# A change to a kernel

A Trainium2 kernel in raw Bass. Each change is traced through the code before it is run; then its result is given, and at the end why.

## The inputs

From the reference program:

~~~python
kernel_name = 'mk_macaron_d2_jaxref_r8_bd8a76'
~~~

The reference program's inputs, by name, type and shape:

~~~text
L0_attn_x: float32 [4, 1024, 128]
L0_attn_Wq: float32 [128, 128]
L0_attn_bq: float32 [128]
L0_attn_Wk: float32 [128, 128]
L0_attn_bk: float32 [128]
L0_attn_Wv: float32 [128, 128]
L0_attn_bv: float32 [128]
L0_attn_Wo: float32 [128, 128]
L0_attn_bo: float32 [128]
L0_attn_W1: float32 [128, 512]
L0_attn_b1: float32 [512]
L0_attn_W2: float32 [512, 128]
L0_attn_b2: float32 [128]
L0_attn_g1: float32 [128]
L0_attn_beta1: float32 [128]
L0_attn_g2: float32 [128]
L0_attn_beta2: float32 [128]
L0_ffn_w_gate: float32 [352, 128]
L0_ffn_w_up: float32 [352, 128]
L0_ffn_w_down: float32 [128, 352]
L1_attn_W_kv: float32 [128, 32]
L1_attn_g_kv: float32 [32]
L1_attn_W_kdec: float32 [32, 128]
L1_attn_W_vdec: float32 [32, 128]
L1_attn_W_q: float32 [128, 64]
L1_attn_W_qdec: float32 [64, 128]
L1_attn_W_krope: float32 [128, 512]
L1_attn_W_qrope: float32 [64, 512]
L1_attn_W_o: float32 [128, 128]
L1_ffn_W: float32 [128, 128]
L1_ffn_b: float32 [128]
L1_ffn_lora_down: float32 [4, 100]
L1_ffn_lora_up: float32 [50, 4]
L1_ffn_down_aux: float32 [100, 128]
L1_ffn_up_aux: float32 [128, 50]
~~~

## The kernel

This version passes the check below. Parts that the changes do not touch are left out, as marked.

~~~python
from contextlib import ExitStack
import numpy as np
import concourse.bass as bass
from concourse import mybir
F32 = mybir.dt.float32
BF16 = mybir.dt.bfloat16
U32 = mybir.dt.uint32
ALU = mybir.AluOpType
ACT = mybir.ActivationFunctionType
AX = mybir.AxisListType
P = 128
B = 4
S = 1024
D = 128
TB = S // P
NT = B * TB
H = 16
HG = 4
NG = H // HG
G = B * NG
V9 = 9
FI = 352
# ... lines 23 to 25 left out
BANK = 512
R2 = 40
FREE = 1
# ... lines 29 to 34 left out
class Attention:
    def __init__(self, name, dims, products, causal):
# ... lines 37 to 40 left out
        self.rows = [dims * len(c) for c in products]
        self.find_depth = 96 if self.rows[0] < 96 else self.rows[0]
        self.rowmax = max(self.find_depth, self.rows[-1])
# ... lines 44 to 56 left out
def build(nc, t):
    ctx = ExitStack()
    with ctx:
# ... lines 60 to 62 left out
        def sem(name):
            stage_sems.append(nc.alloc_semaphore(name=name))
            return stage_sems[-1]
# ... lines 66 to 78 left out
        xs = sb("xs", [P, NT, D])
# ... lines 80 to 83 left out
        stats = sb("stats", [P, NT, 6])
        moments = sb("moments", [P, NT, 2])
        var_eps = sb("var_eps", [P, NT])
        minus_half = sb("minus_half", [P, NT])
        rstd = sb("rstd", [P, NT])
        shift = sb("shift", [P, NT])
        rstd2 = sb("rstd2", [P, NT])
        shift2 = sb("shift2", [P, NT])
        weff = sb("weff", [P, D])
        lora_half_b = sb("lora_half_b", [P, D])
        big = ctx.enter_context(nc.psum_tensor("banks", [P, 8, BANK], F32))
# ... lines 95 to 102 left out
        def free(e, *sems):
            for s in sems:
                e.sem_inc(s, FREE)
# ... lines 106 to 119 left out
        with nc.sbuf_tensor("ones_row", [3, HG * S], BF16) as ones_row, nc.Block() as block:
# ... lines 121 to 129 left out
            def _(pool):
# ... lines 131 to 133 left out
                nc.gpsimd.memset(minus_half[:], -0.5).then_inc(iota_done, 1)
                nc.gpsimd.memset(ones_row[:], 1.0).then_inc(iota_done, 1)
                pool.wait_ge(iota_done, 5)
                nc.gpsimd.affine_select(out=ident[:], in_=ident[:], compare_op=ALU.not_equal, fill=1.0, base=0,
                                        pattern=[[-1, P]], channel_multiplier=1).then_inc(const_done, 1)
                nc.gpsimd.affine_select(out=mask_kq[:], in_=mask_kq[:], compare_op=ALU.is_ge, fill=NEG, base=0,
                                        pattern=[[1, P]], channel_multiplier=-1).then_inc(const_done, 1)
                nc.gpsimd.affine_select(out=mask_qk[:], in_=mask_qk[:], compare_op=ALU.is_ge, fill=NEG, base=0,
                                        pattern=[[-1, P]], channel_multiplier=1).then_inc(const_done, 1)
                pool.wait_ge(const_done, 3)
                nc.gpsimd.tensor_copy(ident_bf[:], ident[:]).then_inc(started, 1)
        def layer_stats(src, eps, second_eps=None, loads=()):
            ph = phase()
            moments_ready = sem(ph + "moments_ready")
            bn_done = sem(ph + "bn_done")
            eps_done = sem(ph + "eps_done")
            pow_done = sem(ph + "pow_done")
            chain_done = sem(ph + "stat_chain")
            weights_in = sem(ph + "weights_in")
            with nc.Block() as block:
                @block.sync
                def _(sp):
                    for dst, source in loads:
                        sp.dma_start(dst, source).then_inc(weights_in, 16)
                    if loads:
# ... lines 159 to 172 stand in the diff
                    chain.n = 1
                    if second_eps is not None:
                        chain(nc.vector.tensor_tensor(rstd2[:], rstd[:], rstd[:], ALU.mult))
# ... lines 176 to 191 stand in the diff
            ub = u.rearrange("p (n k) -> p n k", k=FB)
            chain(nc.vector.tensor_reduce(amax, blocks, AX.X, ALU.max, apply_absolute_value=True))
            chain(nc.vector.tensor_scalar(amax, amax, 1.0 / 6.0, 1e-12, ALU.mult, ALU.max))
            chain(nc.vector.reciprocal(inv, amax))
            chain(nc.vector.tensor_scalar(inv, inv, TIES_DOWN, None, ALU.mult))
            chain(nc.vector.tensor_tensor(ub, blocks, inv.unsqueeze(2).to_broadcast([P, n, FB]), ALU.mult))
            chain(nc.vector.tensor_scalar(e.bitcast(U32), u.bitcast(U32), EXPONENT, None, ALU.bitwise_and))
            chain(nc.vector.tensor_scalar(e, e, 1.0, HALF_STEP, ALU.max, ALU.mult))
            chain(nc.vector.tensor_tensor(u, u, e, ALU.add))
            chain(nc.vector.tensor_tensor(u, u, e, ALU.subtract))
            if finish:
                chain(nc.vector.tensor_tensor(blocks, ub, amax.unsqueeze(2).to_broadcast([P, n, FB]), ALU.mult))
        STEPS = 10
        NW = 2 * NF * D + FI
        gu_t = sb("gu_t", [P, 2 * FI])
        down_t = sb("down_t", [P, NF, D])
        with ExitStack() as local:
            def lb(name, shape, dt=F32):
                return local.enter_context(nc.sbuf_tensor(name, shape, dt))
            w4 = lb("w4", [P, NW])
            w4_u = lb("w4_u", [P, NW])
            w4_e = lb("w4_e", [P, NW])
            w4_max = lb("w4_max", [P, NW // FB])
# ... lines 215 to 231 left out
            with nc.Block() as block:
                @block.sync
                def _(sp):
                    sp.wait_ge(w4_clear, 1)
                    for k, name in enumerate(("w_gate", "w_up")):
                        for f in range(NF):
                            rows = min(P, FI - f * P)
                            c = (k * NF + f) * D
                            sp.dma_start(w4[0:rows, c:c + D], t[name][f * P:f * P + rows, :]).then_inc(w4_loaded, 16)
# ... lines 241 to 246 left out
                def _(dve):
# ... lines 248 to 263 left out
                    nc.vector.tensor_tensor(weff[:], big[:, 5, 0:D], lora_w[:], ALU.add).then_inc(lora_copied, 1)
# ... lines 265 to 267 left out
                def _(pe):
                    pe.wait_ge(w4_chain, STEPS)
                    pe.wait_ge(started, 1)
                    for k in range(2):
                        for f in range(NF):
                            rows = min(P, FI - f * P)
                            c = (k * NF + f) * D
                            nc.tensor.transpose(big[:, k, f * P:f * P + rows], w4[0:rows, c:c + D],
                                                ident[0:rows, 0:rows])
                    for f in range(NF):
                        rows = min(P, FI - f * P)
                        c = 2 * NF * D + f * P
                        last = nc.tensor.transpose(big[0:rows, 2, f * D:(f + 1) * D], w4[:, c:c + rows], ident[:])
# ... lines 281 to 291 left out
        NC = NT // CT
# ... lines 293 to 302 left out
        def fp4_ffn():
            layer_stats(xs, LN_EPS)
            ph = phase()
            with ExitStack() as local:
# ... lines 307 to 340 left out
                with nc.Block() as block:
                    @block.scalar
                    def _(act):
                        def layer_norm(c, s):
                            hold(act, z_turned, FREE + (c - 1) if not isinstance(c, int) or c > 1 else FREE)
                            for k in range(CT):
                                tile = c * CT + k
                                nc.scalar.activation(z[:, s, k * D:(k + 1) * D], xs[:, tile, :], ACT.Identity,
                                                     bias=shift[:, bass.ds(tile, 1)],
                                                     scale=rstd[:, bass.ds(tile, 1)]).then_inc(normed, 1)
# ... lines 351 to 370 left out
                        free(act, up_copied)
# ... lines 372 to 386 left out
                    def _(dve):
                        free(dve, x_added)
# ... lines 389 to 392 left out
                        def add(c):
                            hold(dve, down_ready, FREE + c + 1)
                            x4 = xs[:, bass.ds(c * CT, CT), :]
                            nc.vector.scalar_tensor_tensor(x4, bank(DOWN).rearrange("p (t d) -> p t d", d=D), 0.5, x4,
                                                           ALU.mult, ALU.add).then_inc(x_added, 1)
                        quantize_z(0, 0)
                        def step(c, s):
                            if is_chunk(c + 1):
                                quantize_z(c + 1, 1 - s)
                            if is_chunk(c - 2):
                                add(c - 2)
# ... lines 404 to 409 left out
                        add(NC - 2)
                        add(NC - 1)
                    @block.gpsimd
                    def _(pool):
                        free(pool, h_mul, h_quantized)
# ... lines 415 to 434 left out
                    def _(pe):
                        free(pe, z_turned, gu_ready, h_turned, down_ready)
# ... lines 437 to 469 left out
                            for k in range(CT):
                                for f in range(NF):
                                    w = min(P, FI - f * P)
                                    last = nc.tensor.matmul(big[:, DOWN, k * D:(k + 1) * D],
                                                            hid_t[0:w, s, f, k * P:(k + 1) * P], down_t[0:w, f, :],
                                                            start=(f == 0), stop=(f == NF - 1))
                            last.then_inc(down_ready, 1)
                        chunk_steps(pe, step, 1, NC - 3)
        vt = sb("values", [P, G, TB, HG * V9])
        def cut_units(ph, jobs, local):
            def lb(name, shape, dt=F32):
                return local.enter_context(nc.sbuf_tensor(ph + name, shape, dt))
            units = [(job, half) for half in range(2) for job in jobs]
            NU = len(units)
            DEPTH = 4
            assert NU % DEPTH == 0
            rot = lb("rot", [P, 2, 2, BANK])
            whole = lb("whole", [P, DEPTH, BANK])
            rest = lb("rest", [P, DEPTH, BANK])
            parts = lb("parts", [P, DEPTH, 3, BANK], BF16)
            projected = sem(ph + "projected")
            rotated = sem(ph + "rotated")
            whole_done = sem(ph + "whole_done")
# ... lines 493 to 507 stand in the diff
                    pe.wait_ge(started, 1)
                    s2 = n % 2
                    last = nc.tensor.matmul(bank(4 + 2 * s2), job["w"], job["x"](b, half), start=True, stop=True)
                    if job["w_partner"] is not None:
                        last = nc.tensor.matmul(bank(5 + 2 * s2), job["w_partner"], job["x"](b, half), start=True,
                                                stop=True)
                    last.then_inc(projected, 1)
            def second_difference(e, engine, b, n):
# ... lines 516 to 522 stand in the diff
                    if n < NU:
                        job, half = units[n]
                        s, s2 = n % DEPTH, n % 2
                        dve.wait_ge(projected, FREE + b * NU + (n + 1))
                        earlier(dve, rest_done, b, n)
                        if job["w_partner"] is None:
                            nc.vector.tensor_copy(whole[:, s, :], bank(4 + 2 * s2)).then_inc(whole_done, 1)
                        else:
                            for k, (table, bias) in enumerate(zip(job["tables"], job["bias"])):
                                src = bank(4 + 2 * s2 + k)
                                table = table[:, half * BANK:(half + 1) * BANK]
                                if bias is None:
                                    ins = nc.vector.tensor_tensor(rot[:, s2, k, :], src, table, ALU.mult)
                                else:
                                    ins = nc.vector.scalar_tensor_tensor(rot[:, s2, k, :], src, bias, table,
                                                                         ALU.add, ALU.mult)
                                ins.then_inc(rotated, 1)
                            turned += 2
# ... lines 541 to 547 stand in the diff
                    if n < NU:
                        s = n % DEPTH
                        act.wait_ge(whole_done, FREE + b * NU + (n + 1))
                        before = sum(len(job["rows"]) for job, _ in units[s:n:DEPTH])
                        act.wait_ge(parts_out[s], FREE + (b * NS[s] + before) * 16)
                        nc.scalar.copy(parts[:, s, 0, :], whole[:, s, :]).then_inc(part0_done, 1)
                    if n:
                        s = (n - 1) % DEPTH
                        act.wait_ge(rest_done, FREE + b * NU + n)
                        nc.scalar.copy(parts[:, s, 1, :], rest[:, s, :]).then_inc(part1_done, 1)
            def pool_units(pool, b):
                for n in range(NU + 1):
# ... lines 560 to 572 stand in the diff
                    s = n % DEPTH
                    wait_part2(sp, b, n)
                    sp.sem_inc(units_sent, 1)
                    for p0, np_, group, row0 in job["rows"]:
                        dst = job["dram"].rearrange("g p d (j s) -> g p (d j) s", s=S)[
                            bass.ds(b * NG + group, 1), :, row0:row0 + np_, half * BANK:(half + 1) * BANK]
                        sp.dma_start(dst.rearrange("g p r s -> r (g p) s"),
                                     parts[p0:p0 + np_, s, :, :]).then_inc(parts_out[s], 16)
            def run_units():
                with nc.Block() as block:
                    @block.tensor
                    def _(pe):
                        free(pe, projected)
                        with pe.Fori(0, B) as b:
# ... lines 587 to 593 stand in the diff
                    def _(act):
                        with act.Fori(0, B) as b:
# ... lines 596 to 602 stand in the diff
                    def _(sp):
                        free(sp, *parts_out)
                        with sp.Fori(0, B) as b:
                            sp_units(sp, b)
                        for s in range(DEPTH):
                            sp.wait_ge(parts_out[s], FREE + B * NS[s] * 16)
            run_units()
        def batch(x, b):
            return x[:, bass.ds(b, 1), :].rearrange("p b n -> p (b n)")
        def batch_half(x):
            return lambda b, half: x[:, bass.ds(b, 1), half * BANK:(half + 1) * BANK].rearrange("p b n -> p (b n)")
        def values_out(dve, b, s, value_copied, bias=None):
            src = big[:, 4 + 2 * s:6 + 2 * s, :].rearrange("p a (k g j d) -> p (a k) g j d", k=4, g=NG, j=HG)
            for g in range(NG):
                dst = vt[:, bass.ds(b * NG + g, 1), :, :].rearrange("p g k (j e) -> p (g k) j e", j=HG)[:, :, :, 0:8]
                if bias is None:
                    ins = nc.vector.tensor_copy(dst, src[:, :, g])
                else:
                    row = bias[:, g * HG * 8:(g + 1) * HG * 8].rearrange("p (j d) -> p j d", j=HG)
                    ins = nc.vector.tensor_tensor(dst, src[:, :, g], row.unsqueeze(1).to_broadcast([P, TB, HG, 8]),
                                                  ALU.add)
                ins.then_inc(value_copied, 1)
        def first_prepare(ys):
            ph = phase()
            with ExitStack() as local:
# ... lines 628 to 649 left out
                with nc.Block() as block:
                    @block.scalar
                    def _(act):
                        with act.Fori(0, B // 2) as bb:
# ... lines 654 to 660 left out
                            for s in range(2):
                                for k in range(TB):
                                    tile = (bb * 2 + s) * TB + k
                                    nc.scalar.activation(ys[:, tile, :], xs[:, tile, :], ACT.Identity,
                                                         bias=shift[:, bass.ds(tile, 1)],
                                                         scale=rstd[:, bass.ds(tile, 1)]).then_inc(residual_done, 1)
# ... lines 667 to 672 left out
                    def _(pe):
                        free(pe, xn_turned, value_ready)
# ... lines 675 to 691 left out
                    def _(dve):
                        free(dve, value_copied, xn_kept)
# ... lines 694 to 702 left out
                def job(x, i):
                    return dict(w=w["w" + x][:], w_partner=w["w" + x + "_partner"][:],
                                bias=(cols[:, i:i + 1], cols[:, i + 1:i + 2]), tables=(cos, sin),
                                x=batch_half(xn_t), dram=parts_dram["first", x],
                                rows=[(32 * g, 32, g, 0) for g in range(NG)])
                cut_units(ph, [job("k", 2), job("q", 0)], local)
        SLOTS = 3
        def steps(e, step):
            turns = (G - 1) // SLOTS - 1
            step(0, 0, 0)
            with e.Fori(0, turns) as i:
                step(i * SLOTS + 1, 1, i)
                step(i * SLOTS + 2, 2, i)
                step(i * SLOTS + 3, 0, i + 1)
            for g in range(turns * SLOTS + 1, G):
                step(g, g % SLOTS, g // SLOTS)
        def is_group(g):
            return not isinstance(g, int) or 0 <= g < G
        def near(s, t, k):
            return (s + k) % SLOTS, t + (s + k) // SLOTS
        def attention(a):
            ph = phase()
            scale = float(a.dims) ** -0.5
            last_chunk = len(a.rows) - 1
            ROWMAX = a.rowmax
            tiles = [(kt, j, half, max(half * BANK, kt * P if a.causal else 0)) for kt in range(TB)
                     for j in range(HG) for half in range(2) if not a.causal or kt * P < (half + 1) * BANK]
            NS = len(tiles)
            ends = [1 + max(n for n, x in enumerate(tiles) if x[0] == kt) for kt in range(TB)]
# ... lines 732 to 737 stand in the diff
            def find_bank(s, n):
                return (s * NA + n) % RING
            def score_bank(s, n):
                return RING + (s * NS + n) % RING
            OUT = 2 * RING
            with ExitStack() as local:
                def lb(name, shape, dt=F32):
                    return local.enter_context(nc.sbuf_tensor(ph + name, shape, dt))
                qe = [[lb(f"q{c}_{s}", [P, HG, S], BF16) for c in range(len(a.rows))] for s in range(SLOTS)]
                ke = [[lb(f"k{c}_{s}", [P, HG, S], BF16) for c in range(len(a.rows))] for s in range(SLOTS)]
                vs = [lb(f"v{s}", [P, TB, HG, 32]) for s in range(SLOTS)]
                probs = lb("probs", [P, 2, HG, S])
                outs = lb("outs", [P, SLOTS, S])
                maxes = lb("maxes", [P, HG, TB, 2])
                rowmax = lb("rowmax", [P, HG, TB])
# ... lines 753 to 758 stand in the diff
                found = sem(ph + "found")
                rowmax_done = sem(ph + "rowmax_done")
                rowmax_turned = sem(ph + "rowmax_turned")
                rm_chain = sem(ph + "rm_chain")
                rm_cut = sem(ph + "rm_cut")
                rm_out = sem(ph + "rm_out")
                rm_in = [sem(ph + f"rm_in{s}") for s in range(SLOTS)]
                scores_ready = sem(ph + "scores_ready")
                exp_done = sem(ph + "exp_done")
                pv_done = sem(ph + "pv_done")
# ... lines 769 to 775 stand in the diff
                        e.wait_ge(s, g * per + k)
                def load(sp, g, s):
                    for c, products in enumerate(a.products):
                        for n, (pq, pk) in enumerate(products):
                            r = n * a.dims
                            for dst, x, part in ((qe, "q", pq), (ke, "k", pk)):
                                sp.dma_start(dst[s][c][r:r + a.dims, :, :].rearrange("p j s -> p (j s)"),
                                             parts_dram[a.name, x][bass.ds(g, 1), part, :, :].rearrange(
                                                 "g d s -> (g d) s")).then_inc(operands_in[s], 16)
                with nc.Block() as block:
                    @block.sync
                    def _(sp):
                        free(sp, *out_stored)
                        for s in range(SLOTS):
                            sp.wait_ge(cleared[s], CLEARED)
                            if s < 2:
                                load(sp, s, s)
                            sp.dma_start(ke[s][last_chunk][ROWMAX:ROWMAX + 3, :, :].rearrange("p j s -> p (j s)"),
                                         ones_dram).then_inc(ones_in, 16)
                        def send_rowmax(g, s):
                            sp.wait_ge(rm_cut, g + 1)
                            sp.dma_start(rowmax_dram[s], rm_parts[:]).then_inc(rm_out, 16)
                            sp.wait_ge(rm_out, (g + 1) * 16)
                            sp.dma_start(qe[s][last_chunk][ROWMAX:ROWMAX + 3, :, :].rearrange(
                                "p j (t c) -> p (j t) c", c=P),
                                rowmax_dram[s].rearrange("r p c -> p r c")).then_inc(rm_in[s], 16)
                        def send_out(g, s):
                            sp.wait_ge(out_copied, g + 1)
                            for j in range(HG):
                                sp.dma_start(out_dram_g[bass.ds(g, 1), :, j, :].rearrange("g e s -> (g e) s"),
                                             outs[32 * j:32 * j + V9, s, :]).then_inc(out_stored[s], 16)
                        send_rowmax(0, 0)
                        def step(g, s, t):
                            if is_group(g + 2):
                                after(sp, scores_ready, g, NS, 0)
                                load(sp, g + 2, near(s, t, 2)[0])
                            if is_group(g - 1):
                                send_out(g - 1, near(s, t, -1)[0])
                            if is_group(g + 1):
                                send_rowmax(g + 1, near(s, t, 1)[0])
                        steps(sp, step)
                        send_out(G - 1, (G - 1) % SLOTS)
                        for s in range(SLOTS):
                            sp.wait_ge(out_stored[s], FREE + len(range(s, G, SLOTS)) * HG * 16)
                    @block.gpsimd
                    def _(pool):
# ... lines 822 to 830 stand in the diff
                        copy_values(0, 0)
                        def step(g, s, t):
                            if is_group(g + 1):
                                if not isinstance(g, int) or g >= 2:
                                    pool.wait_ge(pv_done, g * TB - TB)
                                copy_values(g + 1, near(s, t, 1)[0])
                        steps(pool, step)
                    def find(pe, g, s, t, n):
                        after(pe, found, g, NA * FOUND, (n + 1 - RING) * FOUND)
                        if n == 0:
                            pe.wait_ge(operands_in[s], (t + 1) * n_loads * 16)
                        if n == RING - 1:
                            after(pe, rm_cut, g, 1, 0)
                        j, qt, half, w = finds[n]
                        masked = a.causal and half * BANK + w > qt * P
                        bk = find_bank(s, n)
                        r = a.find_depth
                        last = nc.tensor.matmul(bank(bk, w), qe[s][0][0:r, j, qt * P:(qt + 1) * P],
                                                ke[s][0][0:r, j, half * BANK:half * BANK + w],
                                                start=True, stop=not masked)
                        if masked:
                            last = nc.tensor.matmul(big[:, bk, w - P:w], ident_bf[:], mask_qk[:],
                                                    start=False, stop=True)
                        last.then_inc(find_ready, 1)
                    def turned_rowmax(s):
                        return big[0:HG * TB, find_bank(s + 1, RING - 1), 0:P]
                    def turn_rowmax(pe, g, s):
                        pe.wait_ge(rowmax_done, g + 1)
                        nc.tensor.transpose(turned_rowmax(s), rowmax[:].rearrange("p j t -> p (j t)"),
                                            ident[:]).then_inc(rowmax_turned, 1)
                    @block.tensor
                    def _(pe):
                        def scores(g, s, t, n):
                            kt, j, half, c0 = tiles[n]
                            after(pe, exp_done, g, NS, n + 1 - RING)
# ... lines 866 to 869 left out
                            passes = len(a.rows)
# ... lines 871 to 880 left out
                        def pv_pieces(g, s, kt):
                            q0 = kt * P if a.causal else 0
                            halves = [half for half in range(2) if q0 < (half + 1) * BANK]
                            def piece(half):
                                if half == halves[0]:
                                    pe.wait_ge(exp_done, g * NS + ends[kt])
# ... lines 887 to 891 left out
                                for j in range(HG):
                                    last = nc.tensor.matmul(
                                        big[32 * j:32 * j + 32, OUT + half, c0 - half * BANK:BANK],
                                        vs[s][:, kt, j, :], probs[:, kt % 2, j, c0:(half + 1) * BANK],
                                        start=(kt == 0), stop=stop)
                                if half == halves[-1]:
                                    last.then_inc(pv_done, 1)
                            return [lambda half=half: piece(half) for half in halves]
                        for n in range(NA):
                            find(pe, 0, 0, 0, n)
                        turn_rowmax(pe, 0, 0)
                        for n in range(HALF):
                            find(pe, 1, 1, 0, n)
                        pe.wait_ge(ones_in, 16 * SLOTS)
                        def step(g, s, t):
                            begin = 0
                            for kt in range(TB):
                                if kt:
                                    pieces = pv_pieces(g, s, kt - 1)
                                else:
                                    pieces = pv_pieces(g - 1, near(s, t, -1)[0], TB - 1) if is_group(g - 1) else []
                                m = ends[kt] - begin
                                for i in range(m):
                                    n = begin + i
                                    scores(g, s, t, n)
                                    k = 1 if n < NS // 2 else 2
                                    if is_group(g + k):
                                        v = n % (NS // 2)
# ... lines 920 to 927 stand in the diff
                                begin = ends[kt]
                        steps(pe, step)
                        for piece in pv_pieces(G - 1, (G - 1) % SLOTS, TB - 1):
                            piece()
                    @block.vector
                    def _(dve):
                        for s in range(SLOTS):
                            for c in range(len(a.rows)):
                                nc.vector.memset(qe[s][c][:], 0.0).then_inc(cleared[s], 1)
                        nc.vector.memset(maxes[:], NEG).then_inc(rm_chain, 1)
                        dve.wait_ge(rm_chain, 1)
                        C = 4
                        def maxima(g, s, begin, end):
                            for n in range(begin, end):
                                j, qt, half, w = finds[n]
                                dve.wait_ge(find_ready, g * NA + (n + 1))
                                if n == 0:
                                    after(dve, rowmax_done, g, 1, 0)
                                nc.vector.tensor_reduce(maxes[:, j, qt, half:half + 1], bank(find_bank(s, n), w), AX.X,
                                                        ALU.max).then_inc(found, FOUND)
                        def cut_rowmax(g, s):
                            dve.wait_ge(found, (g * NA + NA) * FOUND)
                            after(dve, rowmax_turned, g, 1, 0)
                            nc.vector.tensor_reduce(rowmax[:], maxes[:], AX.X, ALU.max,
# ... lines 952 to 955 left out
                            src = turned_rowmax(s)
                            chain(nc.vector.tensor_copy(rm_parts[:, 0, :], src))
                            chain(nc.vector.tensor_tensor(rm_rest[:], src, rm_parts[:, 0, :], ALU.subtract))
                            chain(nc.vector.tensor_copy(rm_parts[:, 1, :], rm_rest[:]))
                            chain(nc.vector.tensor_tensor(rm_parts[:, 2, :], rm_rest[:], rm_parts[:, 1, :],
                                                          ALU.subtract))
                            dve.sem_inc(rm_cut, 1)
                        maxima(0, 0, 0, NA)
                        cut_rowmax(0, 0)
                        maxima(1, 1, 0, HALF)
                        def step(g, s, t):
                            if is_group(g + 1):
                                maxima(g + 1, near(s, t, 1)[0], HALF, NA)
                                cut_rowmax(g + 1, near(s, t, 1)[0])
                            if is_group(g + 2):
                                maxima(g + 2, near(s, t, 2)[0], 0, HALF)
                        steps(dve, step)
                    @block.scalar
                    def _(act):
# ... lines 975 to 978 left out
                        def step(g, s, t):
                            for n, (kt, j, half, c0) in enumerate(tiles):
                                act.wait_ge(scores_ready, g * NS + (n + 1))
                                if n == 0 or kt != tiles[n - 1][0]:
# ... lines 983 to 987 left out
                                if n == ends[0] and is_group(g - 1):
                                    copy_out(g - 1, *near(s, t, -1))
                        steps(act, step)
                        copy_out(G - 1, (G - 1) % SLOTS, (G - 1) // SLOTS)
        def project_out(dst, wo_in, bo_in):
            ph = phase()
            BH = B * H
            with ExitStack() as local:
# ... lines 996 to 1015 left out
                with nc.Block() as block:
# ... lines 1017 to 1033 left out
                    def _(dve):
                        free(dve, added)
                        dve.wait_ge(small_in, SMALL * 16)
                        for half in range(2):
                            c = slice(half * BANK, (half + 1) * BANK)
# ... lines 1039 to 1043 left out
                        with dve.Fori(0, B // 2) as bb:
# ... lines 1045 to 1053 left out
                            for s in range(2):
                                hold(dve, projected, FREE + bb * 2 + s + 1)
                                x8 = dst[:, bass.ds((bb * 2 + s) * TB, TB), :]
                                nc.vector.tensor_tensor(x8, x8, big[:, 2 * s:2 * s + 2, :].rearrange(
                                    "p a (t d) -> p (a t) d", d=D), ALU.add).then_inc(added, 1)
                    @block.tensor
                    def _(pe):
# ... lines 1061 to 1068 left out
                        free(pe, projected)
# ... lines 1070 to 1079 left out
                    def _(pool):
                        if bo_in is not None:
                            pool.wait_ge(bias_in, 16)
                            nc.gpsimd.tensor_tensor(dst[:], dst[:], bo[:].unsqueeze(1).to_broadcast([P, NT, D]),
                                                    ALU.add).then_inc(bias_added, 1)
        def first_ffn(ys):
            ph = phase()
            NK = FF // P
            with ExitStack() as local:
# ... lines 1089 to 1108 left out
                with nc.Block() as block:
                    @block.scalar
                    def _(act):
                        free(act, relu_done)
                        with act.Fori(0, B // 2) as bb:
                            for s in range(2):
                                hold(act, turned, FREE + bb * 2)
                                for k in range(TB):
                                    tile = (bb * 2 + s) * TB + k
                                    nc.scalar.activation(zn[:, s, k * D:(k + 1) * D], ys[:, tile, :], ACT.Identity,
                                                         bias=shift[:, bass.ds(tile, 1)],
                                                         scale=rstd[:, bass.ds(tile, 1)]).then_inc(normed, 1)
# ... lines 1121 to 1136 left out
                    def _(pe):
                        free(pe, turned, up_ready, down_ready)
# ... lines 1139 to 1172 left out
                    def _(dve):
                        free(dve, added)
                        dve.wait_ge(residual_added, 2)
                        with dve.Fori(0, B // 2) as bb:
                            for h in range(4):
                                hold(dve, down_ready, FREE + bb * 4 + (h + 1))
                                x4 = xs[:, bass.ds(bb * 2 * TB + h * CT, CT), :]
                                nc.vector.tensor_tensor(x4, x4, bank(6 + h % 2).rearrange(
                                    "p (t d) -> p t d", d=D), ALU.add).then_inc(added, 1)
                    @block.gpsimd
                    def _(pool):
                        nc.gpsimd.tensor_tensor(xs[:], xs[:], ys[:], ALU.add).then_inc(residual_added, 1)
                        pool.wait_ge(residual_added, 1)
                        nc.gpsimd.tensor_tensor(xs[:], xs[:], b2[:].unsqueeze(1).to_broadcast([P, NT, D]),
                                                ALU.add).then_inc(residual_added, 1)
        def lora_linear():
            layer_stats(xs, LN_EPS)
            ph = phase()
            with ExitStack() as local:
# ... lines 1192 to 1201 left out
                with nc.Block() as block:
                    @block.scalar
                    def _(act):
                        free(act, copied)
                        with act.Fori(0, B // 2) as bb:
                            for s in range(2):
                                hold(act, turned, FREE + bb * 2)
                                for k in range(TB):
                                    tile = (bb * 2 + s) * TB + k
                                    nc.scalar.activation(xn[:, s, k * D:(k + 1) * D], xs[:, tile, :], ACT.Identity,
                                                         bias=shift[:, bass.ds(tile, 1)],
                                                         scale=rstd[:, bass.ds(tile, 1)]).then_inc(normed, 1)
# ... lines 1214 to 1218 left out
                    def _(pe):
                        free(pe, turned, projected)
# ... lines 1221 to 1238 left out
                    def _(dve):
                        free(dve, added)
                        with dve.Fori(0, B // 2) as bb:
                            for s in range(2):
# ... lines 1243 to 1246 left out
                                nc.vector.scalar_tensor_tensor(x8, banks(4 + 2 * s, 6 + 2 * s), 0.5, x8,
                                                               ALU.mult, ALU.add).then_inc(added, 1)
                    @block.gpsimd
                    def _(pool):
                        with pool.Fori(0, B // 2) as bb:
                            for s in range(2):
                                hold(pool, normed, (bb * 2 + s + 1) * TB)
                                x8 = xs[:, bass.ds((bb * 2 + s) * TB, TB), :]
                                nc.gpsimd.tensor_tensor(x8, x8, lora_half_b[:].unsqueeze(1).to_broadcast(
                                    [P, TB, D]), ALU.add).then_inc(bias_added, 1)
        def second_prepare():
            ph = phase()
            KV, QR = 32, 64
            with ExitStack() as local:
# ... lines 1261 to 1279 left out
                kv_ms = lb("kv_ms", [P, NT])
                kv_rms = lb("kv_rms", [P, NT])
# ... lines 1282 to 1305 left out
                with nc.Block() as block:
                    @block.scalar
                    def _(act):
                        free(act, kv_kept)
# ... lines 1310 to 1313 left out
                        with act.Fori(0, B // 2) as bb:
                            for s in range(2):
                                hold(act, xn_turned, FREE + bb * 2)
                                for k in range(TB):
                                    tile = (bb * 2 + s) * TB + k
                                    nc.scalar.activation(xn[:, s, k * D:(k + 1) * D], xs[:, tile, :], ACT.Identity,
                                                         bias=shift[:, bass.ds(tile, 1)],
                                                         scale=rstd[:, bass.ds(tile, 1)]).then_inc(normed, 1)
# ... lines 1322 to 1337 left out
                    def _(pe):
# ... lines 1339 to 1344 left out
                        free(pe, xn_turned, latent_ready, value_ready)
# ... lines 1346 to 1380 left out
                    def _(dve):
                        free(dve, latent_copied, value_copied, xn_kept)
# ... lines 1383 to 1392 left out
                        chain(nc.vector.tensor_reduce(kv_ms[:], kv_sq[:].rearrange("p b (k r) -> p (b k) r", r=KV),
                                                      AX.X, ALU.add))
                        chain(nc.vector.tensor_scalar(kv_ms[:], kv_ms[:], 1.0 / KV, RMS_EPS, ALU.mult, ALU.add))
# ... lines 1396 to 1408 left out
                    def _(pool):
                        pool.wait_ge(kv_chain, 3)
                        nc.gpsimd.tensor_tensor(kv_rms[:], kv_ms[:], minus_half[:], ALU.pow).then_inc(kv_pow, 1)
                def content(x, w, src):
                    return dict(w=w[:], w_partner=None, x=batch_half(src), dram=parts_dram["second", x],
                                rows=[(32 * g, 32, g, 0) for g in range(NG)])
                def rope(x, w, g):
                    return dict(w=w[:, 0, g, :], w_partner=w[:, 1, g, :], bias=(None, None),
                                tables=(cos, sin), x=batch_half(xn_t), dram=parts_dram["second", x],
                                rows=[(0, P, g, 32)])
# ... lines 1419 to 1421 left out
        def store(src):
            ph = phase()
            stored = sem(ph + "stored")
            with nc.Block() as block:
                @block.sync
                def _(sp):
                    for b in range(B):
                        sp.dma_start(t["out"][b].rearrange("(t p) d -> p t d", p=P),
                                     src[:, b * TB:(b + 1) * TB, :]).then_inc(stored, 16)
# ... lines 1431 to 1437 left out
        with nc.sbuf_tensor("ys", [P, NT, D], F32) as ys:
# ... lines 1439 to 1506 left out
~~~

## The check

Each version is built for the chip and then run in the instruction-level simulator with its race detector on. The run must end, and the outputs must be finite and agree with the reference within bounds. A version can fail by a data race, a semaphore race, a deadlock, NaN or inf, wrong values, a read of memory that it has not written, or a refusal by the build. The simulator fills memory that was never written with NaN and refuses most reads of bytes that still belong to an earlier tile.

## Change 1, to the kernel above

~~~diff
--- before.py
+++ after.py
@@ -159,14 +159,18 @@
                         sp.wait_ge(weights_in, 16 * len(loads))
                 @block.vector
                 def _(dve):
-                    for k in range(NT):
-                        nc.vector.bn_stats(stats[:, k, :], src[:, k, :]).then_inc(bn_done, 1)
-                    dve.wait_ge(bn_done, NT)
-                    for k in range(NT):
-                        nc.vector.bn_aggr(moments[:, k, :], stats[:, k, :]).then_inc(moments_ready, 1)
-                    dve.wait_ge(moments_ready, NT)
-                    nc.vector.tensor_scalar(var_eps[:], moments[:, :, 1], eps, None, ALU.add).then_inc(eps_done, 1)
-                    dve.wait_ge(pow_done, 1)
+                    for b in range(B):
+                        tiles = range(b * TB, (b + 1) * TB)
+                        for k in tiles:
+                            nc.vector.bn_stats(stats[:, k, :], src[:, k, :]).then_inc(bn_done, 1)
+                        dve.wait_ge(bn_done, (b + 1) * TB)
+                        for k in tiles:
+                            nc.vector.bn_aggr(moments[:, k, :], stats[:, k, :]).then_inc(moments_ready, 1)
+                        dve.wait_ge(moments_ready, (b + 1) * TB)
+                        c = slice(b * TB, (b + 1) * TB)
+                        nc.vector.tensor_scalar(var_eps[:, c], moments[:, c, 1], eps, None,
+                                                ALU.add).then_inc(eps_done, 1)
+                    dve.wait_ge(pow_done, B)
                     chain = Chain(dve, chain_done)
                     nc.vector.scalar_tensor_tensor(shift[:], moments[:, :, 0], -1.0, rstd[:],
                                                    ALU.mult, ALU.mult).then_inc(chain_done, 1)
@@ -176,16 +180,19 @@
                         chain(nc.vector.tensor_tensor(rstd2[:], rstd2[:], moments[:, :, 1], ALU.mult))
                         nc.vector.tensor_scalar(var_eps[:], rstd2[:], second_eps, None,
                                                 ALU.add).then_inc(eps_done, 1)
-                        dve.wait_ge(pow_done, 2)
+                        dve.wait_ge(pow_done, B + 1)
                         dve.wait_ge(chain_done, chain.n)
                         chain(nc.vector.tensor_tensor(shift2[:], shift[:], rstd2[:], ALU.mult))
                         chain(nc.vector.tensor_tensor(rstd2[:], rstd[:], rstd2[:], ALU.mult))
                 @block.gpsimd
                 def _(pool):
-                    pool.wait_ge(eps_done, 1)
-                    nc.gpsimd.tensor_tensor(rstd[:], var_eps[:], minus_half[:], ALU.pow).then_inc(pow_done, 1)
+                    for b in range(B):
+                        pool.wait_ge(eps_done, b + 1)
+                        c = slice(b * TB, (b + 1) * TB)
+                        nc.gpsimd.tensor_tensor(rstd[:, c], var_eps[:, c], minus_half[:, c],
+                                                ALU.pow).then_inc(pow_done, 1)
                     if second_eps is not None:
-                        pool.wait_ge(eps_done, 2)
+                        pool.wait_ge(eps_done, B + 1)
                         nc.gpsimd.tensor_tensor(rstd2[:], var_eps[:], minus_half[:], ALU.pow).then_inc(pow_done, 1)
         def quantize(chain, x, u, e, amax, inv, n, finish=True):
             blocks = x.rearrange("p (n k) -> p n k", k=FB)
@@ -493,15 +500,21 @@
             part0_done = sem(ph + "part0_done")
             rest_done = sem(ph + "rest_done")
             part1_done = sem(ph + "part1_done")
-            part2_done = [sem(ph + f"part2_done{s}") for s in range(2)]
+            pool_part2_done = sem(ph + "pool_part2_done")
+            dve_part2_done = sem(ph + "dve_part2_done")
             units_sent = sem(ph + "units_sent")
             parts_out = [sem(ph + f"parts_out{s}") for s in range(DEPTH)]
             NS = [sum(len(job["rows"]) for job, _ in units[s::DEPTH]) for s in range(DEPTH)]
             NR = 2 * sum(job["w_partner"] is not None for job, _ in units)
             def earlier(e, s, b, n, lag=DEPTH):
                 e.wait_ge(s, FREE + b * NU + (n - lag + 1) if n >= lag else FREE + b * NU)
+            def by_dve(n):
+                return n % 4 == 3
             def wait_part2(e, b, n):
-                e.wait_ge(part2_done[n % 2], FREE + b * (NU // 2) + (n // 2 + 1))
+                if by_dve(n):
+                    e.wait_ge(dve_part2_done, FREE + b * (NU // 4) + max(n // 4 + 1, 0))
+                else:
+                    e.wait_ge(pool_part2_done, FREE + b * (3 * NU // 4) + max(n // 4 * 3 + n % 4 + 1, 0))
             def pe_units(pe, b):
                 for n, (job, half) in enumerate(units):
                     earlier(pe, whole_done, b, n, 2)
@@ -516,7 +529,7 @@
                 s = n % DEPTH
                 e.wait_ge(part1_done, b * NU + (n + 1))
                 engine.tensor_tensor(parts[:, s, 2, :], rest[:, s, :], parts[:, s, 1, :],
-                                     ALU.subtract).then_inc(part2_done[n % 2], 1)
+                                     ALU.subtract).then_inc(dve_part2_done if by_dve(n) else pool_part2_done, 1)
             def dve_units(dve, b):
                 turned = 0
                 for n in range(NU + 2):
@@ -541,7 +554,7 @@
                             dve.wait_ge(rotated, b * NR + turned)
                             nc.vector.tensor_tensor(whole[:, s, :], rot[:, s2, 0, :], rot[:, s2, 1, :],
                                                     ALU.add).then_inc(whole_done, 1)
-                    if n >= 2 and n % 2:
+                    if by_dve(n - 2):
                         second_difference(dve, nc.vector, b, n - 2)
             def act_units(act, b):
                 for n in range(NU + 1):
@@ -560,13 +573,10 @@
                     if n < NU:
                         s = n % DEPTH
                         pool.wait_ge(part0_done, b * NU + (n + 1))
-                        if n >= DEPTH:
-                            wait_part2(pool, b, n - DEPTH)
-                        else:
-                            pool.wait_ge(part2_done[n % 2], FREE + b * (NU // 2))
+                        wait_part2(pool, b, n - DEPTH)
                         nc.gpsimd.tensor_tensor(rest[:, s, :], whole[:, s, :], parts[:, s, 0, :],
                                                 ALU.subtract).then_inc(rest_done, 1)
-                    if n % 2:
+                    if n and not by_dve(n - 1):
                         second_difference(pool, nc.gpsimd, b, n - 1)
             def sp_units(sp, b):
                 for n, (job, half) in enumerate(units):
@@ -587,7 +597,7 @@
                             pe_units(pe, b)
                     @block.vector
                     def _(dve):
-                        free(dve, whole_done, part2_done[1])
+                        free(dve, whole_done, dve_part2_done)
                         with dve.Fori(0, B) as b:
                             dve_units(dve, b)
                     @block.scalar
@@ -596,7 +606,7 @@
                             act_units(act, b)
                     @block.gpsimd
                     def _(pool):
-                        free(pool, rest_done, part2_done[0])
+                        free(pool, rest_done, pool_part2_done)
                         with pool.Fori(0, B) as b:
                             pool_units(pool, b)
                     @block.sync
@@ -732,6 +742,7 @@
             finds = [(j, qt, half, min(a.key_tiles(qt) - half * BANK, BANK)) for qt in range(TB) for half in range(2)
                      if a.key_tiles(qt) > half * BANK for j in range(HG)]
             NA = len(finds)
+            assert NA == NS
             HALF = NA // 2
             FOUND = 2
             RING = SLOTS
@@ -753,6 +764,7 @@
                 rm_rest = lb("rm_rest", [HG * TB, P])
                 rm_parts = lb("rm_parts", [HG * TB, 3, P], BF16)
                 cleared = [sem(ph + f"cleared{s}") for s in range(SLOTS)]
+                values_cleared = sem(ph + "values_cleared")
                 operands_in = [sem(ph + f"operands_in{s}") for s in range(SLOTS)]
                 values_in = sem(ph + "values_in")
                 find_ready = sem(ph + "find_ready")
@@ -769,7 +781,7 @@
                 out_copied = sem(ph + "out_copied")
                 out_stored = [sem(ph + f"out_stored{s}") for s in range(SLOTS)]
                 ones_in = sem(ph + "ones_in")
-                CLEARED = 2 * len(a.rows) + 1
+                CLEARED = 2 * len(a.rows)
                 n_loads = 2 * sum(len(c) for c in a.products)
                 def after(e, s, g, per, k):
                     if not (isinstance(g, int) and g * per + k <= 0):
@@ -822,9 +834,9 @@
                         for s in range(SLOTS):
                             for c in range(len(a.rows)):
                                 nc.gpsimd.memset(ke[s][c][:], 0.0).then_inc(cleared[s], 1)
-                            nc.gpsimd.memset(vs[s][:], 0.0).then_inc(cleared[s], 1)
                         for s in range(SLOTS):
-                            pool.wait_ge(cleared[s], CLEARED)
+                            nc.gpsimd.memset(vs[s][:], 0.0).then_inc(values_cleared, 1)
+                        pool.wait_ge(values_cleared, SLOTS)
                         def copy_values(g, s):
                             src = vt[:, bass.ds(g, 1), :, :].rearrange("p g k (j e) -> p (g k) j e", j=HG)
                             nc.gpsimd.tensor_copy(vs[s][:, :, :, 0:V9], src).then_inc(values_in, 1)
@@ -920,8 +932,8 @@
                                         first = HALF * (2 - k)
                                         for x in range(first + v * NA // NS, first + (v + 1) * NA // NS):
                                             find(pe, g + k, *near(s, t, k), x)
-                                        if n == NS // 2 - 1:
-                                            turn_rowmax(pe, g + 1, near(s, t, 1)[0])
+                                    if n == NS // 2 + RING - 2 and is_group(g + 1):
+                                        turn_rowmax(pe, g + 1, near(s, t, 1)[0])
                                     for x, piece in enumerate(pieces):
                                         if i == (x + 1) * m // len(pieces) - 1:
                                             piece()
~~~

### Trace

**Step 1. The hunks in order.**
- `layer_stats`: statistics and the first pow are cut into B=4 column slices. Touches `stats`, `moments`, `var_eps`, `rstd`, `bn_done`, `moments_ready`, `eps_done`, `pow_done`.
- Second-epsilon path: thresholds become `B + 1`.
- `cut_units`: `part2_done[2]` becomes `pool_part2_done` and `dve_part2_done`. `by_dve(n)` is `n % 4 == 3`, and `wait_part2` has new arithmetic.
- `second_difference`: the increment goes by `by_dve(n)`.
- `dve_units`: `if n >= 2 and n % 2` becomes `if by_dve(n - 2)`.
- `pool_units`: `wait_part2(pool, b, n - DEPTH)` is unconditional, and the second difference runs under `n and not by_dve(n - 1)`.
- `free` calls take the new names.
- `attention`: `assert NA == NS`, new `values_cleared`, `CLEARED = 2 * len(a.rows)`, the `vs` memsets move, and `turn_rowmax` moves from score `NS // 2 - 1` to `NS // 2 + RING - 2`.

**Step 2. layer_stats.** NT=32, TB=8. At b=0 DVE issues 8 bn_stats, waits `bn_done` 8, issues 8 bn_aggr, waits `moments_ready` 8, and writes `var_eps[:, 0:8]` with `eps_done` 1. At b=2 the waits are 24, and at b=3 they are 32, with `eps_done` 4. Pool waits 1, 2, 3, 4 and writes `rstd` 8 columns at a time. Can Pool read a column that DVE is writing? DVE's next write is in the next slice, so the bytes are disjoint. `dve.wait_ge(pow_done, B)` precedes the read of all of `rstd`. `minus_half` comes from an earlier block. This part holds.

**Step 3. Second epsilon.** DVE rewrites the whole of `var_eps` only after `pow_done` 4, so all four Pool reads are over. That write raises `eps_done` to 5. Pool waits 5, then raises `pow_done` to 5, and DVE waits 5. The counts agree.

**Step 4. wait_part2 counts.** For `first_prepare` the jobs are k and q over two halves, so NU=4. Pool should do units 0, 1, 2 and DVE unit 3. The Pool count for n=0, 1, 2 is FREE+3b+1, 2, 3, and the DVE count for n=3 is FREE+b+1. For n-DEPTH = -4, `n // 4 * 3 + n % 4 + 1` = -3+0+1 = -2, clamped to 0, which gives FREE+3b. For -2 it is -3+2+1 = 0, and for -1 the DVE form gives 0, hence FREE+b. So these thresholds require exactly one DVE increment per batch and three from Pool.

**Step 5. Pool calls.** n runs over 0..4. n=0 is stopped by `if n and`. n=1, 2, 3 give units 0, 1, 2. n=4 gives unit 3, which `not by_dve(3)` excludes. That is three increments per batch, as step 4 requires.

**Step 6. DVE calls.** `for n in range(NU + 2)` gives n=0..5, and the condition is now `by_dve(n - 2)`:
- n=0: -2 % 4 = 2, false.
- n=1: -1 % 4 = 3 in Python, true.
- n=2, 3, 4: units 0, 1, 2, false.
- n=5: unit 3, true.

Is the call with unit -1 stopped anywhere? The removed `n >= 2` was the guard. `second_difference` opens with `s = n % DEPTH`, directly below its def line, so s=3. Its wait is `e.wait_ge(part1_done, b * NU + (n + 1))`, which for b=0, n=-1 is `>= 0` and is met at once. Nothing stops the call.

**Step 7. What that instruction reads.** It is the subtract `parts[:, 3, 2, :] <- rest[:, 3, :] - parts[:, 3, 1, :]`, issued on DVE in its n=1 trip of batch 0. `rest[:, 3, :]` is written only by Pool for unit 3, after `part0_done` 4. That needs ACT's copy after `whole_done` FREE+4, and so DVE's own unit 3, which is issued two trips later. `parts[:, 3, 1, :]` is written by ACT after `rest_done` for unit 3. `rest` and `parts` are allocated in this call by `lb`, and no printed memset fills them. Both operands are therefore unwritten under these names on every schedule. Whether some earlier phase used those addresses depends on omitted allocations. `vt` alone takes 16·8·36·4 = 73,728 bytes per partition and is allocated after the locals of `fp4_ffn` are released, so `rest` probably sits above what those locals wrote. Fresh memory there is NaN.

**Step 8. Later consequences.** The stray call also increments `dve_part2_done`, because by_dve(-1) is true. After `free` the value is 1, and the stray call makes it 2. The wait of SP for unit 3 in batch 0 is FREE+0+1 = 2, so it can pass before the real subtract of unit 3. The DMA then reads `parts[:, 3, :, :]` while ACT or DVE may still be writing them. In batch 1 the stray subtract waits only for `part1_done >= 4` and rewrites slot 3's third part while the DMA of batch 0 may be reading it. The Trainium skill's DMA page says data has landed only at the full completion count, and DVE does not wait on `parts_out[3]` here. This is a data race, but it is met after the read of step 7.

**Step 9. Attention clears.** `cleared[s]` gets len(rows) from DVE (`qe`) and len(rows) from Pool (`ke`), which equals `CLEARED`. SP waits for all three slots before its ones DMA. `vs` has three Pool memsets, and `pool.wait_ge(values_cleared, SLOTS)` stands before the first `copy_values`. The GPSIMD page warns that consecutive Pool instructions are no barrier between cores, and this wait covers the overwrite anyway. It closes.

**Step 10. Moved turn_rowmax.** Causal: scores are (4·2+4·1)·4 = 48, and finds come to 48 if `key_tiles` (omitted) is (qt+1)·P. Non-causal both are 64. With NA=NS there is one find per score. For NS=48, score 24 issues find(g+2, 0), score 25 issues find(g+2, 1) and then the turn, and score 26 issues find(g+2, 2), which waits `rm_cut >= g+2`. Could the turn be stuck behind that wait? No, because it is issued one score earlier. Its bank is that of find(g+2, 2), last used by the final find of g+1, and `rowmax_done >= g+2` follows that reduction. Finds 0 and 1 use the other two banks, and their `found` waits reach at most the second-last find of g+1, which DVE reduces before the cut. For g=G-2, `is_group(g + 1)` still lets the turn through. There is no deadlock and no bank conflict.

**Step 11. Weighing.** `layer_stats`, the clears and the moved transpose hold. The certain fault is the DVE subtract for unit -1 in the first batch of `first_prepare`: it reads slot 3 of `rest` and `parts` before anything has written them, with a wait of zero. The early SP send and the overwrite under DMA come later. If the simulator let the stale read pass, a data race would be the next failure. The forecast is a read of unwritten memory.

Verdict before the run: it reads memory that it has not written, or goes out of bounds (chance of passing: 3 in 100).

### Result

The version read memory that it had not written, or went out of bounds.

~~~text
RuntimeError: Attempt to read data for sbuf tensor p3_rest (id: 67) accessed memory that's uninitialized
~~~

## Trying a fix

Step 6 found this fault, with step 7 naming the operand: `p3_rest` in the message is `rest` of the first `cut_units` call, read for unit -1 through `if by_dve(n - 2):`. The repair must restore the removed lower bound there; `pool_units` already has its own guard.

~~~diff
--- before.py
+++ after.py
@@ -555,5 +555,5 @@
                             nc.vector.tensor_tensor(whole[:, s, :], rot[:, s2, 0, :], rot[:, s2, 1, :],
                                                     ALU.add).then_inc(whole_done, 1)
-                    if by_dve(n - 2):
+                    if n >= 2 and by_dve(n - 2):
                         second_difference(dve, nc.vector, b, n - 2)
             def act_units(act, b):
~~~

With the bound, DVE issues only units 3, 7 and so on, so `dve_part2_done` rises `NU // 4` times a batch, as `wait_part2` counts, and the early send and overwrite of step 8 go too. Pool keeps three units in four. The attention part has not been reached by the failing run: the added semaphore, the split clears and the moved `turn_rowmax` could still fail there, but their recounted waits close. Chance of passing: 90 in 100.

The patched version passed the check.

The run confirms that the restored bound removes the read of unwritten memory, and no second fault showed behind it; the patched version was not run on a chip. The patch cures the fault: the stray subtract and its increment are both gone. It gives up nothing of the change, since DVE keeps every fourth unit and Pool the other three. The statistics slices, split clears and moved transpose passed together, so none is proven alone.

## Why change 1 failed

The rule comes from the stated check: most instructions, this DVE subtract among them, may not read bytes of a buffer that nothing has written. Before the change `n >= 2` protected these lines: the old parity test was true at n=1 too.

A chip would likely be harmed too (not run): the garbage third part is rewritten, but the stray increment lets SP's DMA leave before the real subtract. In batch 1 the stray write can also hit the slot while its DMA reads it. That is a race too, though the write repeats the third part of batch 0's last unit, since `rest[:, 3, :]` and `parts[:, 3, 1, :]` are not rewritten before it.

The trace in hindsight. The forecast was right. Steps 6 and 7 decided it. Step 6 holds, and so does what step 7 says of the two operands and their writers; its account of the addresses does not.

Step 7 is false in "16·8·36·4 = 73,728 bytes per partition": the product is 18,432. It is also false that `vt` is allocated after the locals of `fp4_ffn` are released: the line `vt = sb(...)` follows the body of `def fp4_ffn()` directly, so it runs before that function can be called. Its "probably sits above what those locals wrote" was a guess built on that figure and that order; the message settles the doubt, since the bytes counted as uninitialized.

Step 9 is false in "SP waits for all three slots before its ones DMA": the loop waits for `cleared[s]` and then starts the ones DMA of slot s, so each DMA follows only the waits of its own and earlier slots. That is enough, since it writes only `ke[s]`, and the conclusion of the step stands.

Step 10 takes `key_tiles` from left-out lines. The patched version keeps the assertion and the moved transpose, so the check accepted both.

The second fault, in step 8, has the same source. The patched version has neither the extra increment nor the overwrite.

To carry over. When a guarded parity test becomes a modulo helper, evaluate the helper at the negative indices of the pipeline's first trips, because Python's `%` maps -1 to the last residue. Then count the stray call's increments as well as its reads.
